# A change to a kernel

A Trainium2 kernel in raw Bass for eight cores. Each change is traced through the code before it is run; then its result is given, and at the end why.

## The inputs

From the reference program:

~~~python
kernel_name = 'mk_prb_d1_jaxref_1024_2ffdf8'
def setup_inputs(seed: int = 0):
    np.random.seed(seed)
    _w = jnp.asarray
    def _L0_attn_setup():
        import jax, jax.numpy as jnp
        import numpy as np
        D_MODEL = 1024
        D_STATE = 128
        D_CONV = 4
        EXPAND = 2
        HEADDIM = 64
        D_INNER = EXPAND * D_MODEL
        NHEADS = D_INNER // HEADDIM
        CONV_DIM = D_INNER + 2 * D_STATE
        D_IN_PROJ = 2 * D_INNER + 2 * D_STATE + NHEADS
        EPS = 1e-05
        B, L = (2, 4096)
        key = jax.random.key(seed)
        ks = jax.random.split(key, 8)
        return {'x': jax.random.normal(ks[0], (B, L, D_MODEL), dtype=jnp.float32), 'in_proj_w': jax.random.normal(ks[1], (D_MODEL, D_IN_PROJ), dtype=jnp.float32) * 0.02, 'conv_w': jax.random.normal(ks[2], (D_CONV, CONV_DIM), dtype=jnp.float32) * 0.2, 'conv_b': jnp.zeros((CONV_DIM,), dtype=jnp.float32), 'norm_w': jnp.ones((D_INNER,), dtype=jnp.float32), 'out_proj_w': jax.random.normal(ks[3], (D_INNER, D_MODEL), dtype=jnp.float32) * 0.02, 'dt_bias': jax.random.normal(ks[4], (NHEADS,), dtype=jnp.float32) * 0.1, 'A_log': jax.random.normal(ks[5], (NHEADS,), dtype=jnp.float32) * 0.1, 'D': jnp.ones((NHEADS,), dtype=jnp.float32)}
    _L0_attn_in = _L0_attn_setup()
    def _L0_ffn_setup():
        import jax, jax.numpy as jnp
        import numpy as np
        NUM_EXPERTS = 8
        TOP_K = 2
        N_EMBD = 1024
        B, T = (4, 2048)
        key = jax.random.key(seed)
        k_x, k_g, k_e = jax.random.split(key, 3)
        x = jax.random.normal(k_x, (B, T, N_EMBD), dtype=jnp.float32)
        scale = 1.0 / np.sqrt(N_EMBD)
        gate_w = jax.random.uniform(k_g, (NUM_EXPERTS, N_EMBD), dtype=jnp.float32, minval=-scale, maxval=scale)
        expert_w = jax.random.uniform(k_e, (NUM_EXPERTS, N_EMBD, N_EMBD), dtype=jnp.float32, minval=-scale, maxval=scale)
        return {'x': x, 'gate_w': gate_w, 'expert_w': expert_w}
    _L0_ffn_in = _L0_ffn_setup()
    _d = {
        "L0_attn_x": _L0_attn_in["x"],
        "L0_attn_in_proj_w": _L0_attn_in["in_proj_w"],
        "L0_attn_conv_w": _L0_attn_in["conv_w"],
        "L0_attn_conv_b": _L0_attn_in["conv_b"],
        "L0_attn_norm_w": _L0_attn_in["norm_w"],
        "L0_attn_out_proj_w": _L0_attn_in["out_proj_w"],
        "L0_attn_dt_bias": _L0_attn_in["dt_bias"],
        "L0_attn_A_log": _L0_attn_in["A_log"],
        "L0_attn_D": _L0_attn_in["D"],
        "L0_ffn_gate_w": _L0_ffn_in["gate_w"],
        "L0_ffn_expert_w": _L0_ffn_in["expert_w"],
    }
    _x0 = _d["L0_attn_x"]
    _d["L0_attn_x"] = jax.random.normal(jax.random.fold_in(jax.random.key(seed), 1), (8, 2048, 1024), dtype=_x0.dtype)
    del _x0
    return _d
~~~

## The kernel

This version passes the check below. Parts that the changes do not touch are left out, as marked.

~~~python
import numpy as np
import ml_dtypes
import concourse.bass as bass
import concourse.mybir as mybir
from concourse.bass_utils import run_bass_kernel_spmd
from contextlib import ExitStack
F32 = mybir.dt.float32
BF16 = mybir.dt.bfloat16
U32 = mybir.dt.uint32
I32 = mybir.dt.int32
BF = ml_dtypes.bfloat16
AF = mybir.ActivationFunctionType
# ... lines 13 to 15 left out
D = 1024
DI = 2048
NH = 32
HP = 64
NCH = 16
NK = 8
NE = 8
NSLOT = 39
EPS = 1e-5
NXC = 6
G_AFTER = [4, 7, 10, 13]
NXU = 36
NZU = 64
C_CW = 0
# ... lines 30 to 45 left out
B_ID = 0
B_LTS = 128
B_ONE = 256
# ... lines 49 to 51 left out
def unit(n):
    if n < 16:
# ... lines 54 to 60 stand in the diff
        self.of = {}
    def add(self, key):
        self.of[key] = self.n
        self.n += 1
def transpose_uses():
    r = Ring()
    for c in range(8):
        r.add(("xn", c))
    for n in range(NXU):
# ... lines 70 to 83 left out
def build_nc():
# ... lines 85 to 103 left out
    with ExitStack() as top:
        E = top.enter_context
        def sem(name):
            return E(nc.semaphore(name))
# ... lines 108 to 118 left out
        xn_act = sem("xn_act")
        xn_pool = sem("xn_pool")
        xn_tr = sem("xn_tr")
        xn_ev = sem("xn_ev")
        dl_mm = sem("dl_mm")
        dl_ev = sem("dl_ev")
        xh_mm = sem("xh_mm")
        halo = sem("halo")
        xb_ev = sem("xb_ev")
# ... lines 128 to 134 stand in the diff
        z_st = [sem("z_st%d" % i) for i in range(4)]
# ... lines 136 to 142 left out
        dec = sem("dec")
# ... lines 144 to 150 left out
        mhalf = sem("mhalf")
        xnd_st = sem("xnd_st")
        hot = sem("hot")
        ids_mm = sem("ids_mm")
        ids_ev = sem("ids_ev")
# ... lines 156 to 166 left out
        sz_ld = [sem("sz_ld%d" % i) for i in range(3)]
# ... lines 168 to 175 stand in the diff
        yb_ev = sem("yb_ev")
# ... lines 177 to 184 left out
        rms = sem("rms")
        o_mm = sem("o_mm")
        fin = sem("fin")
        out_st = [sem("out_st%d" % i) for i in range(NXC)]
        base = (nc.sbuf_base + 63) // 64 * 64
        def at(name, cols, dt, off):
            return nc.alloc_sbuf_tensor_at(name, [128, cols], dt, offset=off)
        o = base
        CF = at("CF", C_END, F32, o)
        o += C_END * 4 + 56
        o = (o + 63) // 64 * 64
        CB = at("CB", B_END, BF16, o)
# ... lines 197 to 215 left out
        SS = at("SS", NCH, F32, o)
# ... lines 217 to 224 stand in the diff
        o += 128
        RSTD = at("RSTD", NCH, F32, o)
        o += 64
        DVB = at("DVB", NH, BF16, o)
        o += 64
# ... lines 230 to 236 stand in the diff
        BFM = at("BFM", L, BF16, o)
# ... lines 238 to 240 left out
        BGO = o
        BTM = at("BTM", L, BF16, BGO)
        GT = at("GT", L, BF16, BGO + L * 2)
        SXF = [at("SXF%d" % i, D, BF16, BGO + i * 2048) for i in range(3)]
# ... lines 245 to 247 left out
        XNO = o
        XN = at("XN", NK * L, BF16, XNO)
        WOUT = at("WOUT", 16 * D, BF16, XNO)
# ... lines 251 to 262 left out
        DTR = at("DTR", 512, F32, room(0, 5))
# ... lines 264 to 267 left out
        LOG = at("LOG", 128, F32, r)
# ... lines 269 to 300 left out
        HOTP = [at("HOTP%d" % i, D, BF16, room(3, 5 + i)) for i in range(2)]
        HOTV = [at("HOTV%d" % i, 8 * 200, BF16, room(1 + i, 5))
                for i in range(2)]
# ... lines 304 to 309 stand in the diff
        p += 16384
        XB = [at("XB%d" % i, 1028, BF16, p + i * 2080) for i in range(2)]
        XTT = [at("XTT%d" % i, D, BF16, p + i * 2080) for i in range(2)]
        p += 2 * 2080
        ACC = [at("ACC%d" % i, D, F32, p + i * 4096) for i in range(2)]
        YST = [at("YST%d" % i, D, BF16, p + i * 4096) for i in range(2)]
# ... lines 316 to 323 left out
        def rooms(name, n, cols, dt, first=()):
            nonlocal w
            size = cols * (4 if dt == F32 else 2)
            made = []
            for i in range(n):
                if i < len(first):
                    made.append(at("%s%d" % (name, i), cols, dt, first[i]))
                else:
                    made.append(at("%s%d" % (name, i), cols, dt, w))
                    w += size
            return made
        SX = rooms("SX", 3, DI, BF16, SXO)
        SZ = rooms("SZ", 3, DI, BF16)
        DTX = rooms("DTX", 2, DI, BF16, [WZO, XSTO])
# ... lines 338 to 344 stand in the diff
        GG = rooms("GG", 2, DI, BF16)
        GTT = rooms("GTT", 2, DI, BF16)
        assert w <= WEO + 8 * 16384
        PA = E(nc.psum_tensor([128, 2048], F32))
        PT = E(nc.psum_tensor([128, 1024], F32))
        PZ = E(nc.psum_tensor([128, 1024], F32))
        PTB = PT[:].bitcast(BF16)
        ident = CB[:, B_ID:B_ID + 128]
        def v3(ap, a):
            return ap.rearrange("p (a b) -> p a b", a=a)
# ... lines 355 to 363 left out
        STORED = [n for n in range(NXU) if unit(n)[0] >= 2]
        sx_no = {n: i for i, n in enumerate(STORED)}
        def read_out(key):
# ... lines 367 to 373 left out
            if kind == "ids":
                return ids_ev, 2
# ... lines 376 to 379 left out
        def tp_wait(e, key):
            n = tp.of[key]
            if n >= 2:
                event, count = read_out(tp_order[n - 2])
# ... lines 384 to 396 stand in the diff
                            ).then_inc(x_ld[c], 16)
            def store_x(n):
                m = sx_no[n]
                ft, half = unit(n)
# ... lines 401 to 415 stand in the diff
                if c < 8:
                    e.wait_ge(xn_act, c + 1)
                elif c % 2:
                    e.wait_ge(xn_act, 8 + (c - 7) // 2)
                else:
                    e.wait_ge(xn_pool, (c - 6) // 2)
                e.dma_start(out=xnd[c * 128:(c + 1) * 128, :], in_=XNT[c][:]
                            ).then_inc(xnd_st, 16)
# ... lines 424 to 429 left out
            e.dma_start(out=CB[:, 128:], in_=d["cb"][:, 128:]
# ... lines 431 to 444 stand in the diff
                if kt == 0:
                    e.wait_ge(z_mm, NZU)
# ... lines 447 to 455 left out
            def chunk_x(c):
                b = c % 3
                if c == 2:
                    e.wait_ge(e_mm, NSLOT)
# ... lines 460 to 464 left out
            def chunk_z(c):
                b = c % 3
                if c == 0:
                    e.wait_ge(e_mm, NSLOT)
# ... lines 469 to 471 left out
            def chunk_res(c):
                b = c % NXC
                if c >= NXC:
                    e.wait_ge(out_st[b], 16 * (c // NXC))
                e.dma_start(out=XC[b][:], in_=d["x"][c * 128:(c + 1) * 128, :]
                            ).then_inc(xc_ld[b], 16)
            def chunk_out(c):
                b = c % NXC
                e.wait_ge(fin, c + 1)
                e.dma_start(out=out[c * 128:(c + 1) * 128, :], in_=XC[b][:]
                            ).then_inc(out_st[b], 16)
            def last_out():
                c = NCH - 1
                b = c % NXC
                for j in range(2):
                    sl = slice(j * 512, j * 512 + 512)
                    e.wait_ge(fin, NCH + j)
                    e.dma_start(out=out[c * 128:(c + 1) * 128, sl],
                                in_=XC[b][:, sl]).then_inc(out_st[b], 16)
# ... lines 491 to 515 left out
            for b in range(NXC):
                extra = 1 if b == (NCH - 1) % NXC else 0
                e.wait_ge(out_st[b], 16 * ((NCH - 1 - b) // NXC + 1 + extra))
        def prog_gpsimd(e):
            def proj_weights(ft):
                b, nth = wt_of(ft)
                if nth == 2:
                    e.wait_ge(xh_mm, 8 + b + 1)
                if nth == 3:
                    e.wait_ge(xh_mm, 16 + 2 * b + 2)
                e.dma_start(out=WT[b][:], in_=d["wx"][ft]
                            ).then_inc(wt_ld[b], 16)
            def z_weights(blk):
                if blk >= 2:
                    e.wait_ge(z_mm, 16 * (blk - 1))
                e.dma_start(out=WZ[blk % 2][:], in_=d["wz"][blk]
                            ).then_inc(wz_ld[blk % 2], 16)
            def expert_row(i, k):
                e.dma_start(out=WE[k][:, i * D:(i + 1) * D],
                            in_=d["we"][i][:, k * D:(k + 1) * D]
                            ).then_inc(we_ld, 16)
            def expert(i):
                for k in range(NK):
                    expert_row(i, k)
            def rstd_of(c):
                e.wait_ge(ln_st, c + 1)
                e.tensor_scalar(RSTD[:, c:c + 1], MV[:, 2 * c + 1:2 * c + 2],
                                EPS, None, ALU.add).then_inc(rstd, 1)
                e.wait_ge(rstd, 2 * c + 1)
                e.tensor_tensor(RSTD[:, c:c + 1], RSTD[:, c:c + 1], MHALF[:],
                                ALU.pow).then_inc(rstd, 1)
                e.wait_ge(rstd, 2 * c + 2)
            def shift_of(c):
                e.tensor_scalar(NB[:, c:c + 1], MV[:, 2 * c:2 * c + 1],
                                RSTD[:, c:c + 1], -1.0, ALU.mult, ALU.mult
                                ).then_inc(nbias, 1)
            def slot_in(s):
# ... lines 553 to 558 stand in the diff
                    out=XST[s % 3][:], out_offset=None, in_=xnd,
                    in_offset=bass.IndirectOffsetOnAxis(
                        ap=IDX[:, s:s + 1], axis=0)
                ).then_inc(xs_ld[s % 3], 16)
            e.dma_start(out=WDG[:], in_=d["wdg"]).then_inc(wdg_ld, 16)
            proj_weights(0)
# ... lines 565 to 579 stand in the diff
                shift_of(c + 1)
# ... lines 581 to 616 stand in the diff
                b = c % NXC
                if c == 0:
# ... lines 619 to 625 stand in the diff
                        ap=PU1[:, c:c + 1], axis=0)).then_inc(y1_ld[b], 16)
            def add_second(c):
                b = c % NXC
                e.wait_ge(y1_ld[b], 16 * (c // NXC + 1))
                e.indirect_dma_start(
                    out=U[b][:], out_offset=None, in_=ysd,
                    in_offset=bass.IndirectOffsetOnAxis(
# ... lines 633 to 655 stand in the diff
                    e.wait_ge(xn_act, c + 1)
                elif c % 2:
                    e.wait_ge(xn_act, 8 + (c - 7) // 2)
                else:
                    e.wait_ge(xn_pool, (c - 6) // 2)
# ... lines 661 to 663 left out
                dst = tpb(("xn", c), True)
                for k in range(NK):
                    li = e.transpose(dst[:, k * 128:(k + 1) * 128],
                                     XNT[c][:, k * 128:(k + 1) * 128], ident)
                li.then_inc(xn_tr, 1)
            def dt_gate(c):
# ... lines 670 to 677 stand in the diff
                                  WDG[:, k * 40:(k + 1) * 40],
                                  start=(k == 0), stop=(k == NK - 1))
                li.then_inc(dl_mm, 1)
            def x_proj(n):
                ft, half = unit(n)
                b, nth = wt_of(ft)
# ... lines 684 to 691 left out
                for k, j in order:
                        if n == 0 and k == 0:
                            e.wait_ge(xn_ev, 4 * (j + 1))
                        li = e.matmul(
# ... lines 696 to 698 left out
                            XN[:, k * L + half * D + j * 512:
                               k * L + half * D + (j + 1) * 512],
                            start=(k == 0), stop=(k == NK - 1))
                li.then_inc(xh_mm, 1)
# ... lines 703 to 715 stand in the diff
                li.then_inc(z_mm, 1)
            def segments():
# ... lines 718 to 722 left out
                dst = tpb(("seg", 1))
                e.matmul(dst[:, 0:480], CF[:, C_MAFT:C_MAFT + 128],
# ... lines 725 to 728 left out
            def ranks():
# ... lines 730 to 732 left out
                dst = tpb(("rank", 0))
# ... lines 734 to 741 left out
                for c in range(NCH):
                    li = e.matmul(dst[:, 128:136], CB[:, B_ONE:B_ONE + 128],
                                  MSUM[:, c * 8:(c + 1) * 8],
                                  start=(c == 0), stop=(c == NCH - 1))
                li.then_inc(rank_mm, 1)
            def slot_ids(g):
                if g == 0:
                    tp_wait(e, ("ids", 0))
                dst = tpb(("ids", 0))[:, 0:200]
                e.wait_ge(hot, g + 1)
                for i in range(8):
                    li = e.matmul(dst, HOTP[g % 2][:, i * 128:(i + 1) * 128],
# ... lines 754 to 756 left out
                li.then_inc(ids_mm, 1)
# ... lines 758 to 761 left out
            for n in range(NXU):
                x_proj(n)
                if n < 8:
                    xn_transpose(8 + n)
# ... lines 766 to 782 stand in the diff
                for j in range(4):
                    c = 4 * q4 + j
                    li = e.matmul(dst[:, j * 128:(j + 1) * 128],
# ... lines 786 to 788 left out
                li.then_inc(g_mm, 1)
            def slot_transpose(s):
                e.wait_ge(xs_ld[s % 3], 16 * (s // 3 + 1))
                tp_wait(e, ("slot", s))
                dst = tpb(("slot", s), True)
                for k in range(NK):
                    li = e.transpose(dst[:, k * 128:(k + 1) * 128],
                                     XST[s % 3][:, k * 128:(k + 1) * 128],
                                     ident)
                li.then_inc(st_tr, 1)
            def slot_expert(s):
                if s == 0:
                    e.wait_ge(we_ld, 16 * NK * NE)
                if s < 2:
                    e.wait_ge(acc0, NXU - 1 + s)
# ... lines 804 to 811 left out
                for k in range(NK):
                    for j in range(2):
                        li = e.matmul(
# ... lines 815 to 823 left out
                e.free_register(held.lookup((first + 512) * 2).val)
# ... lines 825 to 831 stand in the diff
                if s + 1 < NSLOT:
# ... lines 833 to 836 left out
            def p_half(c, h):
                e.wait_ge(dtx, c + 1)
                if c == 0 and h == 0:
                    e.wait_ge(e_ev, NSLOT)
# ... lines 841 to 849 left out
                for j in range(2):
                    o_ = h * 1024 + j * 512
                    li = e.matmul(PA[:, j * 512:(j + 1) * 512],
# ... lines 853 to 855 left out
                li.then_inc(p_mm, 1)
            def y_half(c, h):
# ... lines 858 to 860 left out
                if c == 0 and h == 0:
                    e.wait_ge(dtx, 1)
                    e.wait_ge(e_ev, NSLOT - 1)
# ... lines 864 to 873 left out
                for j in range(2):
                    o_ = h * 1024 + j * 512
                    li = e.matmul(PA[:, 1024 + j * 512:1536 + j * 512],
# ... lines 877 to 879 left out
                li.then_inc(y_mm, 1)
            def y_transpose(c):
                e.wait_ge(gate, c + 1)
                if c == 0:
                    e.wait_ge(st_ev, NSLOT)
                else:
                    e.wait_ge(yt_ev, 2 * c)
                for k in range(16):
                    li = e.transpose(PTB[:, k * 128:(k + 1) * 128],
                                     GG[c % 2][:, k * 128:(k + 1) * 128],
                                     ident)
                    if k % 8 == 7:
                        li.then_inc(yt_tr, 1)
            def out_proj(c):
                if c == 0:
# ... lines 895 to 901 stand in the diff
                    order = [(k, j) for j in range(2) for k in range(16)]
# ... lines 903 to 923 stand in the diff
                    y_half(0, 0)
# ... lines 925 to 936 left out
        def prog_scalar(e):
            def normalise(c):
# ... lines 939 to 941 left out
                e.activation(XNT[c][:], XR[c][:], AF.Identity,
                             scale=RSTD[:, c:c + 1], bias=NB[:, c:c + 1]
                             ).then_inc(xn_act, 1)
            def xn_out(c):
                e.wait_ge(xn_tr, c + 1)
# ... lines 947 to 949 left out
            def x_out(n):
                ft, half = unit(n)
                b = n % 2
                ps = PA[:, b * 1024:(b + 1) * 1024]
                e.wait_ge(xh_mm, n + 1)
# ... lines 955 to 960 left out
                else:
                    e.wait_ge(halo, ft + 1)
                    e.copy(XB[b][:, 0:4], HALO[:, (1 + ft) * 4:(2 + ft) * 4])
                e.copy(XB[b][:, 4:1028], ps).then_inc(xb_ev, 1)
                if n >= 2:
                    e.wait_ge(silu, n - 1)
                e.activation(ACC[b][:], ps, AF.Identity,
                             scale=CF[:, C_CW + ft * 4:C_CW + ft * 4 + 1],
                             bias=CF[:, C_CB + ft:C_CB + ft + 1]
                             ).then_inc(acc0, 1)
# ... lines 971 to 978 stand in the diff
                e.wait_ge(z_mm, u + 1)
# ... lines 980 to 996 stand in the diff
                if c < 7:
# ... lines 998 to 1000 left out
            for n in range(NXU + 1):
                if n < 4:
                    normalise(9 + 2 * n)
                if n < NXU:
# ... lines 1005 to 1019 stand in the diff
                                 ).then_inc(dt_sp, 1)
# ... lines 1021 to 1025 left out
                if n == 11:
                    e.wait_ge(seg_mm, 1)
                    e.activation(EC[:], tpb(("seg", 0)), AF.Exp)
                    e.activation(E2[:], tpb(("seg", 0)), AF.Exp, scale=-1.0
                                 ).then_inc(seg_exp, 1)
# ... lines 1031 to 1038 stand in the diff
                             AF.Identity, scale=CF[:, C_NW + kt:C_NW + kt + 1]
                             ).then_inc(wo_cast, 1)
            def slot_t_out(s):
                e.wait_ge(st_tr, s + 1)
                if s < 2:
                    e.wait_ge(conv, NXU - 1 + s)
                else:
                    e.wait_ge(e_mm, s - 1)
# ... lines 1047 to 1053 stand in the diff
                    slot_t_out(s + 1)
                if 2 <= s < 18:
                    out_weight(s - 2)
            def y_out(c, h):
# ... lines 1058 to 1060 left out
                e.copy(YB[:, h * 1024:(h + 1) * 1024],
                       PA[:, 1024:2048]).then_inc(yb_ev, 1)
            def yt_out(c, h):
                e.wait_ge(yt_tr, 2 * c + h + 1)
                if c >= 2:
                    e.wait_ge(o_mm, c - 1)
                e.copy(GTT[c % 2][:, h * 1024:(h + 1) * 1024],
                       PTB[:, h * 1024:(h + 1) * 1024]).then_inc(yt_ev, 1)
            def square(c):
                e.wait_ge(gate, c + 1)
# ... lines 1071 to 1084 stand in the diff
                if c >= 1:
                    yt_out(c - 1, 0)
                if c < NCH:
# ... lines 1088 to 1094 stand in the diff
            def stats(c):
                e.wait_ge(x_ld[c], 16)
                e.drain()
                e.bn_stats(BST[:, 0:6], XR[c][:, 0:512])
                e.bn_stats(BST[:, 6:12], XR[c][:, 512:1024])
                e.drain()
                e.bn_aggr(MV[:, 2 * c:2 * c + 2], BST[:]).then_inc(ln_st, 1)
            def x_conv(n):
                ft, half = unit(n)
# ... lines 1104 to 1106 left out
                for t in range(1, 4):
                    if t > 1:
                        e.drain()
                    li = e.scalar_tensor_tensor(
# ... lines 1111 to 1113 left out
                li.then_inc(conv, 1)
            def first_of(m, mask):
                e.drain()
                e.tensor_tensor(v3(EQ[:], NCH), v3(m, NCH),
                                inner(MXP[:], NCH, 8), ALU.is_equal)
                e.drain()
                e.tensor_tensor(v3(PRI[:], NCH), v3(EQ[:], NCH),
                                mid(CF[:, C_IOTR:C_IOTR + 8], NCH, 8),
                                ALU.mult)
                e.drain()
                e.reduce_max(MXP[:], v3(PRI[:], NCH), axis=AX.X)
                e.drain()
                e.tensor_tensor(v3(mask, NCH), v3(PRI[:], NCH),
# ... lines 1127 to 1133 stand in the diff
                                mid(CF[:, C_DTB:C_DTB + NH], NCH, NH), ALU.add)
                e.drain()
                e.scalar_tensor_tensor(DTE[:], DTR[:], -1.0, DTR[:],
                                       ALU.mult, ALU.max).then_inc(dt_abs, 1)
            def top_two():
                e.reduce_max(TOP1[:], v3(LOG[:], NCH), axis=AX.X)
                e.drain()
                e.tensor_copy(MXP[:], TOP1[:])
                first_of(LOG[:], M1[:])
                e.scalar_tensor_tensor(LG2[:], M1[:], -3e38, LOG[:],
                                       ALU.mult, ALU.add)
                e.drain()
                e.reduce_max(TOP2[:], v3(LG2[:], NCH), axis=AX.X)
                e.drain()
# ... lines 1148 to 1153 left out
            def dt_second():
# ... lines 1155 to 1157 left out
                e.drain()
# ... lines 1159 to 1163 left out
                e.drain()
                e.reciprocal(W12[:, 0:16], TOP1[:])
                e.drain()
                e.tensor_tensor(W12[:, 16:32], DLT[:], W12[:, 0:16], ALU.mult)
                e.drain()
                e.tensor_copy(WHI[:], W12[:])
                e.drain()
                e.tensor_tensor(WRES[:], W12[:], WHI[:], ALU.subtract)
                e.drain()
                e.tensor_copy(WMID[:], WRES[:])
                e.drain()
# ... lines 1175 to 1219 left out
            def one_hot(g):
# ... lines 1221 to 1246 left out
                for i, part in enumerate((WHI, WMID, WLO)):
                    li = e.tensor_tensor(
                        hv[:, :, 80 + i * 40:120 + i * 40], v3(HIT[:], 8),
                        inner(part[:, i8], 8, 40), ALU.mult)
                li.then_inc(hot, 1)
            def ids_out():
# ... lines 1253 to 1256 left out
                e.drain()
# ... lines 1258 to 1260 left out
                e.drain()
                e.tensor_copy(IDX[:], IDF[:]).then_inc(ids_ev, 1)
                e.tensor_tensor(WSL[:], WSL[:], ps[:, 160:200], ALU.add
                                ).then_inc(ids_ev, 1)
# ... lines 1265 to 1268 left out
            for n in range(NXU):
# ... lines 1270 to 1284 left out
                if n == 13:
                    e.wait_ge(cb_ld, 16)
                    e.wait_ge(xnd_st, 16 * NCH)
# ... lines 1288 to 1290 left out
                    ids_out()
# ... lines 1292 to 1299 stand in the diff
                                v3(tpb(("g", q4)), 4),
                                mid(CB[:, B_MLE:B_MLE + 128], 4, 128),
                                ALU.mult).then_inc(g_ev, 1)
            def slot_out(s):
# ... lines 1304 to 1306 left out
                e.tensor_scalar(YST[s % 2][:],
                                PA[:, (s % 2) * 1024:(s % 2 + 1) * 1024],
                                WSL[:, s:s + 1], None, ALU.mult
                                ).then_inc(e_ev, 1)
            def decay_x(c):
# ... lines 1312 to 1315 left out
                if c == 1:
                    e.wait_ge(st_tr, NSLOT)
                if c >= 2:
                    e.wait_ge(y_mm, 2 * (c - 1))
                e.tensor_tensor(v3(DTX[c % 2][:], HP), v3(SX[b][:], HP),
                                mid(DTER[:, c * NH:(c + 1) * NH], HP, NH),
                                ALU.mult).then_inc(dtx, 1)
            def skip_x(c):
                if c == 1:
                    e.wait_ge(e_mm, NSLOT)
# ... lines 1326 to 1328 left out
            def state_new(c, h):
                e.wait_ge(p_mm, 2 * c + h + 1)
                sl = slice(h * 1024, (h + 1) * 1024)
                e.tensor_tensor(v3(S[(c + 1) % 2][:, sl], 32),
                                v3(PA[:, 0:1024], 32),
                                mid(WST[:, c * NH:(c + 1) * NH], 32, NH),
                                ALU.mult).then_inc(s_new, 1)
            def decay_y(c, h):
                e.wait_ge(yb_ev, 2 * c + h + 1)
                sl = slice(h * 1024, (h + 1) * 1024)
                e.tensor_tensor(v3(T1[:, sl], 32), v3(YB[:, sl], 32),
                                mid(EC[:, c * NH:(c + 1) * NH], 32, NH),
                                ALU.mult).then_inc(t1, 1)
            def gating(c):
                b = c % 3
                e.drain()
                e.tensor_tensor(T2[:], T1[:], XD[c % 2][:], ALU.add)
# ... lines 1346 to 1348 left out
                    e.wait_ge(yt_tr, 2 * (c - 1))
# ... lines 1350 to 1364 stand in the diff
                                           ).then_inc(fin, 1)
            for s in range(NSLOT):
# ... lines 1367 to 1373 left out
                    decay_x(1)
# ... lines 1375 to 1382 stand in the diff
                    state_new(c, 1)
# ... lines 1384 to 1386 left out
                if 2 <= c + 1 < NCH:
# ... lines 1388 to 1393 stand in the diff
            blk.scalar(prog_scalar)
# ... lines 1395 to 1467 left out
~~~

## The check

Each version is built for the chip and then run in the instruction-level simulator with its race detector on. The run must end, and the outputs must be finite and agree with the reference within bounds. A version can fail by a data race, a semaphore race, a deadlock, NaN or inf, wrong values, a read of memory that it has not written, or a refusal by the build. The simulator fills memory that was never written with NaN and refuses most reads of bytes that still belong to an earlier tile.

## Change 1, to the kernel above

~~~diff
--- before.py
+++ after.py
@@ -54,7 +54,7 @@
         return n % 8, n // 8
     return 8 + (n - 16) // 2, (n - 16) % 2
 def z_after(n):
-    return 2 * (n - 7) if n >= 8 else 0
+    return 6 + 2 * (n - 7) if n >= 8 else max(n - 1, 0)
 class Ring:
     def __init__(self):
         self.n = 0
@@ -128,7 +128,7 @@
         acc0 = sem("acc0")
         conv = sem("conv")
         silu = sem("silu")
-        sx_st = [sem("sx_st%d" % i) for i in range(3)]
+        sx_st = [sem("sx_st%d" % i) for i in range(4)]
         btm_ld = sem("btm_ld")
         z_mm = sem("z_mm")
         z_ev = sem("z_ev")
@@ -168,8 +168,8 @@
         xc_ld = [sem("xc_ld%d" % i) for i in range(NXC)]
         y1_ld = [sem("y1_ld%d" % i) for i in range(NXC)]
         y2_add = [sem("y2_add%d" % i) for i in range(NXC)]
-        iroot = sem("iroot")
-        u_ev = sem("u_ev")
+        o_ev = sem("o_ev")
+        u_sum = sem("u_sum")
         dtx = sem("dtx")
         xd = sem("xd")
         y_mm = sem("y_mm")
@@ -217,8 +217,6 @@
         o += 64
         RMS = at("RMS", NCH, F32, o)
         o += 64
-        ROOT = at("ROOT", NCH, F32, o)
-        o += 64
         BST = at("BST", 12, F32, o)
         o += 64
         MV = at("MV", 2 * NCH, F32, o)
@@ -230,7 +228,6 @@
         NB = at("NB", NCH, F32, o)
         o += 64
         MHALF = at("MHALF", 1, F32, o)
-        HALF = at("HALF", 1, F32, o + 32)
         o += 64
         HALO = at("HALO", 19 * 4, BF16, o)
         o += 192
@@ -304,6 +301,7 @@
         p = o
         XSTO = p
         XST = [at("XST%d" % i, D, BF16, p + i * 2048) for i in range(3)]
+        SXF.append(at("SXF3", D, BF16, p + 4096))
         p += 3 * 2048
         WZO = p
         WZ = [at("WZ%d" % i, NK * 512, BF16, p + i * 8192) for i in range(2)]
@@ -338,7 +336,6 @@
         XD = rooms("XD", 2, DI, BF16, [WZO + 4096])
         XC = rooms("XC", NXC, D, F32)
         U = rooms("U", NXC, D, BF16)
-        UR = rooms("UR", 2, D, BF16)
         S = rooms("S", 2, DI, BF16)
         YB, T1, T2, SQJ = [rooms(n, 1, DI, BF16)[0]
                            for n in ("YB", "T1", "T2", "SQJ")]
@@ -384,13 +381,15 @@
                 e.wait_ge(event, count)
         def wt_of(ft):
             return ft % 8, ft // 8 + 1
+        def z_bank(u):
+            return u % 2 if u >= 6 else 0
         def silu_out(n):
             ft, half = unit(n)
             if ft == 0:
                 return BFM[:, half * D:(half + 1) * D]
             if ft == 1:
                 return CFM[:, half * D:(half + 1) * D]
-            return SXF[sx_no[n] % 3][:]
+            return SXF[sx_no[n] % 4][:]
         def prog_sync(e):
             def tokens(c):
                 e.dma_start(out=XR[c][:], in_=d["x"][c * 128:(c + 1) * 128, :]
@@ -401,15 +400,15 @@
                 e.wait_ge(silu, n + 1)
                 e.dma_start(out=sxd[(ft - 2) * 128:(ft - 1) * 128,
                                     half * D:(half + 1) * D],
-                            in_=SXF[m % 3][:]).then_inc(sx_st[m % 3], 16)
+                            in_=SXF[m % 4][:]).then_inc(sx_st[m % 4], 16)
             def store_z(u):
                 blk, c = u // 16, u % 16
                 e.wait_ge(z_ev, u + 1)
                 e.dma_start(out=szd[c, :, blk * 512:(blk + 1) * 512],
                             in_=ZST[u % 4][:]).then_inc(z_st[u % 4], 16)
             def all_stored():
-                for i in range(3):
-                    e.wait_ge(sx_st[i], 16 * (11 if i < 2 else 10))
+                for i in range(4):
+                    e.wait_ge(sx_st[i], 16 * 8)
                 for i in range(4):
                     e.wait_ge(z_st[i], 16 * 16)
             def store_tokens(c):
@@ -431,14 +430,16 @@
                         ).then_inc(cb_ld, 16)
             for c in range(8, NCH):
                 tokens(c)
-            for c in range(NCH):
+            for c in range(10):
                 store_tokens(c)
             for n in range(NXU + 1):
+                if n < 6:
+                    store_tokens(10 + n)
                 if n >= 1 and n - 1 in sx_no:
                     store_x(n - 1)
-                if 8 <= n < NXU:
-                    store_z(z_after(n - 1))
-                    store_z(z_after(n - 1) + 1)
+                if n < NXU:
+                    for u in range(z_after(n - 1), z_after(n)):
+                        store_z(u)
             for u in range(z_after(NXU - 1), NZU):
                 store_z(u)
             def out_weights(kt):
@@ -553,6 +554,8 @@
                 if s == 0:
                     e.wait_ge(ids_ev, 2)
                     e.wait_ge(xnd_st, 16 * NCH)
+                if s == 2:
+                    e.wait_ge(sx_st[3], 16 * 8)
                 if s >= 3:
                     e.wait_ge(st_tr, s - 2)
                 e.indirect_dma_start(
@@ -565,15 +568,17 @@
             proj_weights(1)
             e.memset(HALO[:], 0.0).then_inc(zero, 1)
             e.memset(MHALF[:], -0.5).then_inc(mhalf, 1)
-            e.memset(HALF[:], 0.5).then_inc(mhalf, 1)
-            e.wait_ge(mhalf, 2)
+            e.wait_ge(mhalf, 1)
             for c in range(8):
                 rstd_of(c)
                 shift_of(c)
-                if c >= 4:
+                if c == 4 or c == 5:
                     proj_weights(c - 2)
-            proj_weights(6)
-            proj_weights(7)
+                if c == 6:
+                    z_weights(0)
+                if c == 7:
+                    proj_weights(4)
+            proj_weights(5)
             for c in range(8, NCH, 2):
                 rstd_of(c)
                 rstd_of(c + 1)
@@ -581,36 +586,45 @@
                 e.tensor_scalar(XNT[c][:], XR[c][:], MV[:, 2 * c:2 * c + 1],
                                 RSTD[:, c:c + 1], ALU.subtract, ALU.mult
                                 ).then_inc(xn_pool, 1)
-            z_weights(0)
-            z_weights(1)
-            e.wait_ge(xn_act, 12)
-            e.wait_ge(xn_pool, 4)
-            expert(0)
-            proj_weights(8)
-            proj_weights(9)
-            expert(1)
-            proj_weights(10)
-            proj_weights(11)
-            expert(2)
-            proj_weights(12)
-            proj_weights(13)
-            expert(3)
-            proj_weights(14)
-            proj_weights(15)
-            e.wait_ge(xn_tr, NCH)
-            e.wait_ge(xnd_st, 16 * NCH)
-            expert(7)
-            z_weights(2)
-            proj_weights(16)
-            proj_weights(17)
-            e.wait_ge(dec, 1)
-            e.wait_ge(ids_ev, 2)
-            expert(5)
-            z_weights(3)
-            for ft in range(10, 18):
-                e.wait_ge(xh_mm, 2 * ft + 2)
-                expert_row(4, ft % 8)
-                expert_row(6, ft % 8)
+                if c < 12:
+                    proj_weights(6 + (c - 8) // 2)
+            for n in range(4, NXU + 1):
+                e.wait_ge(xh_mm, n)
+                if 9 <= n <= 16:
+                    proj_weights(n - 1)
+                if n == 10:
+                    z_weights(1)
+                if n == 17:
+                    z_weights(2)
+                if n == 18 or n == 20:
+                    proj_weights(7 + n // 2)
+                if n == 25:
+                    z_weights(3)
+                if n == 4:
+                    e.wait_ge(xn_act, 8)
+                if n == 12:
+                    e.wait_ge(xn_act, 12)
+                    e.wait_ge(xn_pool, 4)
+                if n == 20:
+                    e.wait_ge(xn_tr, NCH)
+                    e.wait_ge(xnd_st, 16 * NCH)
+                if n == 24:
+                    e.wait_ge(dec, 1)
+                    e.wait_ge(ids_ev, 2)
+                if n < 28:
+                    i = (0, 1, 2, 3, 7, 5)[(n - 4) // 4]
+                    expert_row(i, (n - 4) % 4 * 2)
+                    expert_row(i, (n - 4) % 4 * 2 + 1)
+                if n == 34:
+                    slot_in(0)
+                    slot_in(1)
+                if n >= 22 and n % 2 == 0:
+                    if n == 22:
+                        e.wait_ge(ids_ev, 2)
+                    expert_row(4, (n // 2 - 1) % 8)
+                    expert_row(6, (n // 2 - 1) % 8)
+            for s in range(2, NSLOT):
+                slot_in(s)
             for s in range(NSLOT):
                 slot_in(s)
             def fetch_first(c):
@@ -619,7 +633,7 @@
                     e.wait_ge(ys_st[0], 16 * 20)
                     e.wait_ge(ys_st[1], 16 * 19)
                 if c >= NXC:
-                    e.wait_ge(u_ev, c - NXC + 1)
+                    e.wait_ge(fin, c - NXC + 1)
                 e.indirect_dma_start(
                     out=U[b][:], out_offset=None, in_=ysd,
                     in_offset=bass.IndirectOffsetOnAxis(
@@ -633,23 +647,19 @@
                         ap=PU2[:, c:c + 1], axis=0),
                     compute_op=ALU.add).then_inc(y2_add[b], 16)
             fetch_first(0)
+            fetch_first(1)
             add_second(0)
-            fetch_first(1)
-            add_second(1)
-            fetch_first(2)
             for c in range(NCH):
                 e.wait_ge(ssq, c + 1)
-                e.tensor_scalar(ROOT[:, c:c + 1], SS[:, c:c + 1], EPS, None,
+                e.tensor_scalar(RMS[:, c:c + 1], SS[:, c:c + 1], EPS, None,
                                 ALU.add).then_inc(ms_eps, 1)
                 e.wait_ge(ms_eps, c + 1)
-                e.tensor_tensor(RMS[:, c:c + 1], ROOT[:, c:c + 1], MHALF[:],
+                e.tensor_tensor(RMS[:, c:c + 1], RMS[:, c:c + 1], MHALF[:],
                                 ALU.pow).then_inc(rms, 1)
-                e.tensor_tensor(ROOT[:, c:c + 1], ROOT[:, c:c + 1], HALF[:],
-                                ALU.pow).then_inc(iroot, 1)
-                if c + 3 < NCH:
-                    fetch_first(c + 3)
                 if c + 2 < NCH:
-                    add_second(c + 2)
+                    fetch_first(c + 2)
+                if c + 1 < NCH:
+                    add_second(c + 1)
         def prog_tensor(e):
             def xn_transpose(c):
                 if c < 8:
@@ -670,8 +680,9 @@
                 e.wait_ge(xn_ev, c + 1)
                 if c == 0:
                     e.wait_ge(wdg_ld, 16)
-                dst = PZ[:, (c // 8) * 512 + (c % 8) * 40:
-                         (c // 8) * 512 + (c % 8) * 40 + 40]
+                if c == 8:
+                    e.wait_ge(dl_ev, 1)
+                dst = PZ[:, 512 + (c % 8) * 40:552 + (c % 8) * 40]
                 for k in range(NK):
                     li = e.matmul(dst, XN[:, k * L + c * 128:
                                           k * L + (c + 1) * 128],
@@ -703,13 +714,16 @@
             def z_proj(u):
                 blk, c = u // 16, u % 16
                 e.wait_ge(wz_ld[blk % 2], 16 * (blk // 2 + 1))
-                if u == 0:
-                    e.wait_ge(dl_ev, 1)
-                if u >= 2:
+                if 1 <= u <= 6:
+                    e.wait_ge(z_ev, u)
+                if u == 7:
+                    e.wait_ge(dl_ev, 2)
+                if u >= 8:
                     e.wait_ge(z_ev, u - 1)
+                b = z_bank(u)
                 for k in range(NK):
                     li = e.matmul(
-                        PZ[:, (u % 2) * 512:(u % 2 + 1) * 512],
+                        PZ[:, b * 512:(b + 1) * 512],
                         XN[:, k * L + c * 128:k * L + (c + 1) * 128],
                         WZ[blk % 2][:, k * 512:(k + 1) * 512],
                         start=(k == 0), stop=(k == NK - 1))
@@ -766,17 +780,14 @@
                     dt_gate(7 + n)
                 if n == 7:
                     dt_gate(15)
-                if n >= 8:
-                    z_proj(z_after(n - 1))
-                    z_proj(z_after(n - 1) + 1)
+                for u in range(z_after(n - 1), z_after(n)):
+                    z_proj(u)
                 if n == 11:
                     segments()
                 if n == 12:
                     ranks()
                 if 15 <= n < 19:
                     slot_ids(n - 15)
-            for u in range(z_after(NXU - 1), NZU - 4):
-                z_proj(u)
             def products(q4):
                 tp_wait(e, ("g", q4))
                 dst = tpb(("g", q4))
@@ -825,7 +836,7 @@
                 e.free_register(reg)
                 li.then_inc(e_mm, 1)
             slot_transpose(0)
-            for u in range(NZU - 4, NZU):
+            for u in range(z_after(NXU - 1), NZU):
                 z_proj(u)
             e.wait_ge(route, 1)
             for s in range(NSLOT):
@@ -895,7 +906,7 @@
                     e.wait_ge(z_ev, NZU)
                     e.wait_ge(wo_cast, 16)
                 else:
-                    e.wait_ge(fin, c)
+                    e.wait_ge(o_ev, c)
                 if c < NCH - 1:
                     order = [(k, j) for k in range(16) for j in range(2)]
                 else:
@@ -903,21 +914,14 @@
                 for k, j in order:
                     if k % 8 == 0 and j == 0:
                         e.wait_ge(yt_ev, 2 * c + k // 8 + 1)
-                    e.matmul(PZ[:, j * 512:(j + 1) * 512],
-                             GTT[c % 2][:, k * 128:(k + 1) * 128],
-                             WOUT[:, k * D + j * 512:k * D + (j + 1) * 512],
-                             start=(k == 0), stop=False)
+                    li = e.matmul(PZ[:, j * 512:(j + 1) * 512],
+                                  GTT[c % 2][:, k * 128:(k + 1) * 128],
+                                  WOUT[:, k * D + j * 512:
+                                       k * D + (j + 1) * 512],
+                                  start=(k == 0), stop=(k == 15))
                     if c == NCH - 1 and k == 15:
-                        e.wait_ge(u_ev, c + 1)
-                        e.matmul(PZ[:, j * 512:(j + 1) * 512], ident,
-                                 UR[c % 2][:, j * 512:(j + 1) * 512],
-                                 start=False, stop=True).then_inc(o_mm, 1)
+                        li.then_inc(o_mm, 1)
                 if c < NCH - 1:
-                    e.wait_ge(u_ev, c + 1)
-                    for j in range(2):
-                        li = e.matmul(PZ[:, j * 512:(j + 1) * 512], ident,
-                                      UR[c % 2][:, j * 512:(j + 1) * 512],
-                                      start=False, stop=True)
                     li.then_inc(o_mm, 1)
             for c in range(NCH + 1):
                 if c == 0:
@@ -971,8 +975,8 @@
             def x_silu(n):
                 e.wait_ge(conv, n + 1)
                 m = sx_no.get(n, 0)
-                if m >= 3:
-                    e.wait_ge(sx_st[m % 3], 16 * (m // 3))
+                if m >= 4:
+                    e.wait_ge(sx_st[m % 4], 16 * (m // 4))
                 e.activation(silu_out(n), ACC[n % 2][:], AF.Silu
                              ).then_inc(silu, 1)
             def z_out(u):
@@ -980,17 +984,16 @@
                 if u >= 4:
                     e.wait_ge(z_st[u % 4], 16 * (u // 4))
                 e.activation(ZST[u % 4][:],
-                             PZ[:, (u % 2) * 512:(u % 2 + 1) * 512], AF.Silu
+                             PZ[:, z_bank(u) * 512:(z_bank(u) + 1) * 512],
+                             AF.Silu
                              ).then_inc(z_ev, 1)
-            def dt_out():
-                e.wait_ge(dl_mm, NCH)
-                for h in range(2):
-                    src = v3(PZ[:, h * 512:h * 512 + 320], 8)
-                    e.copy(v3(DTR[:], NCH)[:, h * 8:(h + 1) * 8, :],
-                           src[:, :, 0:32])
-                    li = e.copy(v3(LOG[:], NCH)[:, h * 8:(h + 1) * 8, :],
-                                src[:, :, 32:40])
-                li.then_inc(dl_ev, 1)
+            def dt_out(h):
+                e.wait_ge(dl_mm, 8 * (h + 1))
+                src = v3(PZ[:, 512:832], 8)
+                e.copy(v3(DTR[:], NCH)[:, h * 8:(h + 1) * 8, :],
+                       src[:, :, 0:32])
+                e.copy(v3(LOG[:], NCH)[:, h * 8:(h + 1) * 8, :],
+                       src[:, :, 32:40]).then_inc(dl_ev, 1)
             e.wait_ge(zero, 1)
             normalise(0)
             for c in range(8):
@@ -1005,15 +1008,17 @@
                     x_out(n)
                 if n < 8:
                     xn_out(8 + n)
+                if n == 0:
+                    dt_out(0)
                 if n >= 1:
                     x_silu(n - 1)
                 if n == 7:
                     e.activation(ANEG[:], CF[:, C_ALOG:C_ALOG + NH], AF.Exp
                                  ).then_inc(a_neg, 1)
-                    dt_out()
-                if 8 <= n < NXU:
-                    z_out(z_after(n - 1))
-                    z_out(z_after(n - 1) + 1)
+                    dt_out(1)
+                if n < NXU:
+                    for u in range(z_after(n - 1), z_after(n)):
+                        z_out(u)
                 if n == 8:
                     e.wait_ge(dt_abs, 1)
                     e.activation(DTE[:], DTE[:], AF.Exp, scale=-1.0
@@ -1031,8 +1036,6 @@
                     e.wait_ge(seg_mm, 2)
                     e.activation(WST[:, 0:480], tpb(("seg", 1))[:, 0:480],
                                  AF.Exp).then_inc(wst_ev, 1)
-            for u in range(z_after(NXU - 1), NZU - 4):
-                z_out(u)
             def out_weight(kt):
                 e.wait_ge(wo_ld[kt % 2], 16 * (kt // 2 + 1))
                 e.activation(WOUT[:, kt * D:(kt + 1) * D], WOS[kt % 2][:],
@@ -1047,7 +1050,7 @@
                 e.copy(XTT[s % 2][:], tpb(("slot", s), True)
                        ).then_inc(st_ev, 1)
             slot_t_out(0)
-            for u in range(NZU - 4, NZU):
+            for u in range(z_after(NXU - 1), NZU):
                 z_out(u)
             for s in range(NSLOT):
                 if s + 1 < NSLOT:
@@ -1071,14 +1074,6 @@
                 e.activation(SQJ[:], GG[c % 2][:], AF.Square,
                              scale=float(DI ** -0.5),
                              accum_out=SS[:, c:c + 1]).then_inc(ssq, 1)
-            def unscaled(c):
-                b = c % NXC
-                e.wait_ge(iroot, c + 1)
-                e.wait_ge(y2_add[b], 16 * (c // NXC + 1))
-                if c >= 2:
-                    e.wait_ge(o_mm, c - 1)
-                e.activation(UR[c % 2][:], U[b][:], AF.Identity,
-                             scale=ROOT[:, c:c + 1]).then_inc(u_ev, 1)
             for c in range(NCH + 1):
                 if c < NCH:
                     y_out(c, 0)
@@ -1088,7 +1083,6 @@
                     y_out(c, 1)
                 if c >= 1:
                     yt_out(c - 1, 1)
-                    unscaled(c - 1)
                 if c < NCH:
                     square(c)
         def prog_vector(e):
@@ -1127,7 +1121,7 @@
                                 inner(MXP[:], NCH, 8), ALU.is_equal)
                 e.drain()
             def dt_first():
-                e.wait_ge(dl_ev, 1)
+                e.wait_ge(dl_ev, 2)
                 e.wait_ge(a_neg, 1)
                 e.tensor_scalar_mul(ANEG[:], ANEG[:], -1.0)
                 e.tensor_tensor(v3(DTR[:], NCH), v3(DTR[:], NCH),
@@ -1292,8 +1286,8 @@
             def products_out(q4):
                 e.wait_ge(g_mm, q4 + 1)
                 if q4 == 0:
-                    for i in range(3):
-                        e.wait_ge(sx_st[i], 16 * (11 if i < 2 else 10))
+                    for i in range(4):
+                        e.wait_ge(sx_st[i], 16 * 8)
                     for i in range(4):
                         e.wait_ge(z_st[i], 16 * 16)
                 e.tensor_tensor(v3(GT[:, q4 * 512:(q4 + 1) * 512], 4),
@@ -1350,15 +1344,29 @@
                 e.drain()
                 e.tensor_tensor(GG[c % 2][:], T2[:], SZ[b][:], ALU.mult
                                 ).then_inc(gate, 1)
-            def finish(c):
+            def residual(c):
                 b = c % NXC
                 e.wait_ge(rms, c + 1)
                 e.wait_ge(xc_ld[b], 16 * (c // NXC + 1))
-                for j in range(2 if c == NCH - 1 else 1):
+                e.wait_ge(o_mm, c + 1)
+                e.scalar_tensor_tensor(XC[b][:], PZ[:], RMS[:, c:c + 1],
+                                       XC[b][:], ALU.mult, ALU.add
+                                       ).then_inc(o_ev, 1)
+            def expert_sum(c):
+                b = c % NXC
+                e.wait_ge(xc_ld[b], 16 * (c // NXC + 1))
+                e.wait_ge(y2_add[b], 16 * (c // NXC + 1))
+                e.drain()
+                e.tensor_tensor(XC[b][:], U[b][:], XC[b][:], ALU.add
+                                ).then_inc(u_sum if c == NCH - 1 else fin, 1)
+            def last_residual():
+                c = NCH - 1
+                b = c % NXC
+                e.wait_ge(rms, c + 1)
+                e.drain()
+                for j in range(2):
                     sl = slice(j * 512, j * 512 + 512)
-                    if c < NCH - 1:
-                        sl = slice(0, D)
-                    e.wait_ge(o_mm, c + 1 + j)
+                    e.wait_ge(o_mm, NCH + j)
                     e.scalar_tensor_tensor(XC[b][:, sl], PZ[:, sl],
                                            RMS[:, c:c + 1], XC[b][:, sl],
                                            ALU.mult, ALU.add
@@ -1375,8 +1383,8 @@
             for c in range(NCH + 2):
                 if c < NCH - 1:
                     state_new(c, 0)
-                if c >= 2:
-                    finish(c - 2)
+                if 2 <= c <= NCH:
+                    residual(c - 2)
                 if c < NCH:
                     decay_y(c, 0)
                 if c < NCH - 1:
@@ -1388,6 +1396,12 @@
                     decay_x(c + 1)
                 if c + 1 < NCH:
                     skip_x(c + 1)
+                if 2 <= c <= NCH:
+                    expert_sum(c - 2)
+                if c == NCH:
+                    expert_sum(NCH - 1)
+                if c == NCH + 1:
+                    last_residual()
         with nc.Block() as blk:
             blk.tensor(prog_tensor)
             blk.vector(prog_vector)
~~~

### Trace

1. The diff in order.
 - `z_after` now gives `6 + 2*(n-7)` from n=8 and `max(n-1, 0)` before it.
 - Semaphores: `sx_st` goes from 3 to 4; `iroot` and `u_ev` give way to `o_ev` and `u_sum`.
 - Buffers: `ROOT`, `HALF` and `UR` go; `SXF3` is added at `p + 4096`.
 - `z_bank`, `silu_out`, `store_x` and `all_stored` change, together with the store order on the sync queue.
 - `slot_in` gains a wait at s=2.
 - GpSimd's weight loads become a loop over n=4..36, with slot loads added.
 - The GpSimd tail drops `ROOT` and shortens the prefetch.
 - TensorE: `dt_gate`, `z_proj`, the z loop, and `out_proj` without the `UR` matmul.
 - ScalarE: `x_silu`, `z_out`, `dt_out(h)`, and `unscaled` removed.
 - VectorE: `dt_first`, `products_out`, and `finish` split into `residual`, `expert_sum` and `last_residual`.

2. z units. `z_after(-1)` to `z_after(1)` are 0, then n=2 gives 1, n=7 gives 6, n=8 gives 8 and n=35 gives 62. The ranges cover units 0..61, and `range(z_after(NXU - 1), NZU)` adds 62 and 63. TensorE, ScalarE and the sync queue use the same ranges, so 64 units run once each.

3. PZ banks. Does an early z unit meet the dt logits? `z_bank` gives 0 for u<6, 0 for u=6 and 1 for u=7. Units 0..6 use columns 0..511, while `dt_gate` writes from 512, another bank. Bank 0 is reused after `z_ev >= u` for u=1..6. Unit 7 waits for `dl_ev >= 2`, set once both copies have read bank 1. Unit 8 waits for `z_ev >= 7`, which is unit 6 in bank 0. For `dt_gate(8)`, `dl_ev >= 1` means the first eight have been read out. ScalarE issues `dt_out(0)` at n=0 and `dt_out(1)` at n=7 before unit 5's `z_out`. TensorE's printed gates for c=8..15 lie within n<=7, so this closes.

4. SXF ring. There are 32 stored units over four buffers, so eight stores each: 16*8 = 128 in both lists of waits. m=4 waits for `sx_st[0] >= 16`, m=31 for `sx_st[3] >= 112`. SXF3 occupies 2048 bytes at p+4096, exactly `XST[2]`. Slot 2 waits for `sx_st[3] >= 128`, so all of its stores have read those bytes before the gather writes there.

5. Weight loads. Ft 8 is loaded at n=9 and needs `xh_mm >= 9`, which the loop has just waited for. Ft 16 comes at n=18 and needs 18. `z_weights(1)` at n=10 precedes unit 16 at n=13. `z_weights(2)` at n=17 needs `z_mm >= 16`; unit 15 runs at n=12. `z_weights(3)` at n=25 needs 32 and precedes unit 48 at n=29. No cycle shows. Rows of experts 0,1,2,3,7,5 are issued two at a time for n=4..27. Experts 4 and 6 get eight rows at even n=22..36, with (n//2-1)%8 = 2..7,0,1. Each expert gets eight rows, keeping `we_ld` at 16*64. The layout lines of some overlaid buffers are left out.

6. Slot loads. The loop has `if n == 34:` with `slot_in(0)` and `slot_in(1)`. After it comes the added
 `for s in range(2, NSLOT):` / `slot_in(s)`,
 and the following unchanged context is
 `for s in range(NSLOT):` / `slot_in(s)`.
 Is the old loop really kept? The hunk's new side claims 45 lines: 3 leading context, 39 added, 3 trailing context. The trailing three are the old loop's two lines and `def fetch_first(c):`. The count fits, so the old loop stays. All 39 slots are fetched, then all 39 again.

7. Do waits make the second pass harmless? On the first pass slot 36 writes `XST[0]` after `st_tr >= 34`, slot 37 writes `XST[1]` after 35, and slot 38 writes `XST[2]` after 36. The second pass then calls `slot_in(0)`. Its waits are `ids_ev >= 2` and `xnd_st >= 256`, both met long before; the `st_tr` wait applies only from s=3. So GpSimd issues a gather of slot 0 into `XST[0]` knowing only `st_tr >= 36`, that is, transposes 0..35 are done. Slot 36 is still due to be transposed out of `XST[0]`; its completion would be `st_tr = 37`.

8. Could another order save it? TensorE transposes slot 36 after `xs_ld[0] >= 16*13 = 208`, and nothing makes the second gather follow that read. GpSimd also never waits for `xs_ld`, so the two gathers into `XST[0]`, for slots 36 and 0, are unordered writes. The Trainium skill's DMA page says that DMAs sharing an engine or queue are not ordered and that only the completion semaphore orders them. `slot_in(1)` does the same to `XST[1]` against slot 37. `slot_in(2)` adds only the satisfied `sx_st[3]` wait and overwrites slot 38's `XST[2]`. For s=3..38 the waits ask at most `st_tr >= 36`, already met, so the whole second pass is free to run.

9. More consequences. The second pass also increments `xs_ld[s % 3]`: the wait for 208 on `xs_ld[0]` can be met by the extra gather as well as by slot 36's, a semaphore race. Later `DTX1` lies on XSTO, and for those bytes `decay_x(1)` waits only for `st_tr >= NSLOT`; the repeated gathers can still write there. No wait hangs on this, because the extra counts only exceed thresholds.

10. The tail. `RMS` is raised to -0.5 in place after `ms_eps`. `fetch_first(c+2)` waits for `fin >= c-3`, reached by an earlier `expert_sum`. `residual` reads PZ after `o_mm` and frees it with `o_ev`; `out_proj(c)` waits for `o_ev >= c`. A drain separates the two updates of XC. `fin` is 15 before `last_residual`, which makes it 16 and 17, matching `NCH + j`. `out_proj` closes each group with `stop=(k == 15)`, and `UR` and `unscaled` vanish together. This part closes.

11. Weighing. The repeated slot loop is certain on every schedule: the second `slot_in(0)` has no wait that covers slot 36. Both a data race on `XST[0]` and a semaphore race on `xs_ld[0]` arise from that one gather. The overwrite comes before the gather's completion increment, so the memory conflict is expected to be reported first. Wrong values would be only a later effect.

Verdict before the run: it fails with a data race (chance of passing: 3 in 100).

### Result

The version failed with a data race.

~~~text
RaceCondition: Single-core race (core 0)
WRITE(XST0_160) without proper synchronization with prior op READ(XST0_160) which is PE instruction #2276, but this WRITE is only synchronized with PE instructions through #2259. The current op is SDMA packets on SWDGE queue 0 (qPoolDynamic) engines 0,1,2,3,4,5,6,7,8,9,10,11,12,13,14,15 (#126 on engine 0).
Prior Instruction I-4300 :  PE Matmult out=[dt.bfloat16@PT_211_set:[[2048, 128], [1, 128]]] in=[dt.bfloat16@CB_44_set:[[640, 128], [1, 128]], dt.bfloat16@XST0_160_set:[[1024, 128], [1, 128]]] start_tensor_calc=True stop_tensor_calc=True is_transpose=True tile_size=(128, 128) tile_position=(0, 0) 
Current Instruction I-8160 :  PL DMACopy out=[dt.bfloat16@XST0_160_set:[[1024, 128], [1, 1024]]] in=[dt.bfloat16@xnd_set:[[1024, 2048], [1, 1024]], dt.uint32@IDX_52_set:[[40, 128], [1, 1]], R[Pool_last_index]] queue=qPoolDynamic mode=Copy oob_is_err=True cce_op=AluOpType.bypass single_packet=False ant_dge_precooked=False  update:S[xs_ld0]+=16
~~~

## Trying a fix

Step 7 found this: WRITE(XST0_160) is I-8160, the second `slot_in(0)`. The message's PE #2276, the unread transpose of slot 36, lies past #2259, where `st_tr >= 36` reaches. Deleting the leftover full loop also clears steps 8 and 9; each slot then loads once.

~~~diff
--- before.py
+++ after.py
@@ -626,6 +626,4 @@
             for s in range(2, NSLOT):
                 slot_in(s)
-            for s in range(NSLOT):
-                slot_in(s)
             def fetch_first(c):
                 b = c % NXC
~~~

Slots 0 and 1 load at n=34 and slots 2 to 38 follow, so 39 gathers remain, 13 per buffer, matching the last `xs_ld` wait of 208. Each overwrite then waits for its own earlier transpose through `st_tr >= s - 2`. No space changes. The main risk is a fault hidden so far: expert rows now load two at a time, over buffers whose layout lines are left out, and the tail runs unrepeated for the first time. Chance of passing: 85 in 100.

The patched version passed the check.

The run confirms that removing the repeated loop clears the race and that nothing behind it fails the check; the patched version was not run on a chip. The patch cures the fault and gives up nothing: the loads at `n == 34` stay. The instruction that each PE number stands for is a likely reading, since `slot_expert` is partly left out. "The tail runs unrepeated for the first time" is false: only the slot loop was repeated. Removing the added slot loads instead, at `n == 34` and in `for s in range(2, NSLOT)`, would also load each slot once, but it would undo that part of the change.

## Why change 1 failed

The deciding rule is from the message: a write must be ordered after the prior read of the same bytes. Before the change one loop issued each slot once, and from `s = 3` the wait `st_tr >= s - 2` covered the previous user of the buffer. A chip is exposed too: as the Trainium skill's DMA page says, any semaphore wait happens on the issuing sequencer before dispatch. GpSimd makes no wait that covers the transpose of slot 36 before it issues this gather, so wrong rows may be transposed (not run).

The trace in hindsight. The verdict before the run was right, by the true cause. Step 6 decided it, confirming by the hunk's 45 lines that the old loop stays; steps 7 and 8 found the uncovered slot 36.

The semaphore race on `xs_ld[0]` in step 9 was not reported; it comes from the same repeated gathers, and the patched version has neither. The patched run shows no fault in the z banks, SXF ring, weight loads and tail of steps 2 to 5 and 10. Step 3 on `dt_gate`, step 5 on overlaid layouts and step 9 on `decay_x` leaned partly on left-out lines.

To carry over. When a change moves a loop's DMA issues elsewhere, check that the old loop is among the removed lines. If it remains, test its first trips, whose buffer-reuse waits are skipped, against the last users of the same ring buffers.
